# A change to a kernel

A Trainium2 kernel in raw Bass. Each change is traced through the code before it is run; then its result is given, and at the end why.

## The inputs

From the reference program:

~~~python
kernel_name = 'mk_gnn_resnorm_d4_gnn_r8_ad32a9'
~~~

The reference program's inputs, by name, type and shape:

~~~text
x: float32 [6250, 256]
src: int32 [100000]
dst: int32 [100000]
edge_type_8: int32 [100000]
L0_gnn_weight: float32 [8, 256, 256]
L0_gnn_h_bias: float32 [256]
L0_gnn_loop_weight: float32 [256, 256]
L1_gnn_W_l: float32 [256, 256]
L1_gnn_b_l: float32 [256]
L1_gnn_W_r: float32 [256, 256]
L1_gnn_gamma: float32 [256]
L1_gnn_beta: float32 [256]
L2_gnn_W0: float32 [256, 256]
L2_gnn_al0: float32 [4, 64]
L2_gnn_ar0: float32 [4, 64]
L2_gnn_W1: float32 [256, 256]
L2_gnn_al1: float32 [4, 64]
L2_gnn_ar1: float32 [4, 64]
L2_gnn_W2: float32 [256, 256]
L2_gnn_al2: float32 [4, 64]
L2_gnn_ar2: float32 [4, 64]
L3_gnn_W: float32 [256, 256]
~~~

## The kernel

This version passes the check below. Parts that the changes do not touch are left out, as marked.

~~~python
import concourse.bass as bass
from concourse import mybir
from contextlib import ExitStack
FP = mybir.dt.float32
BF = mybir.dt.bfloat16
I32 = mybir.dt.int32
ALU = mybir.AluOpType
ACT = mybir.ActivationFunctionType
AX = mybir.AxisListType
P = 128
N = 6250
E = 100000
D = 256
H = 4
DH = D // H
# ... lines 16 to 22 stand in the diff
CH = -(-T // P)
RING = 32
UG = 16
GV = 3
GRING = GV * UG
S = -(-(T + NB - 1) // RING) * RING
KG = S // UG
assert KG % GV == 1
SC = -(-(S + UG) // P)
SP_ = SC * P
RT = SC * P
NODST = 7000
NF = 5
BIG = 3.0e38
W4 = D + H
LN_EPS = 1e-5
# ... lines 39 to 44 stand in the diff
    def __init__(self, eng, sem, at=0):
        self.eng, self.sem, self.at, self.n = eng, sem, at, 0
    def done(self, ins):
        self.n += 1
        ins.then_inc(self.sem, 1)
    def met(self):
        self.eng.wait_ge(self.sem, self.at + self.n)
    def link(self, ins):
        self.done(ins)
        self.met()
def wait_apart(eng, sem, value, passed):
    eng.wait_ge(sem, value)
    eng.sem_inc(passed, 1)
def build(nc, x, src, dst, etype, w_rel, h_bias, w_loop, w_l, b_l, w_r, gamma, beta,
# ... lines 59 to 61 left out
    def sb(name, shape, dt, c=None):
        return (c or ctx).enter_context(nc.sbuf_tensor(name, shape, dt))
    def sem(name):
        if name not in sems:
            sems[name] = nc.alloc_semaphore(name=name)
        return sems[name]
    tiles_gathered = nc.alloc_semaphore(name="tiles_gathered")
    waits_met = nc.alloc_semaphore(name="waits_met")
    def clear_sems():
        numbers = sorted(s.num for s in sems.values())
        with nc.Block() as block:
            @block.gpsimd
            def _(pool):
                while numbers:
                    lo = hi = numbers.pop(0)
                    while numbers and numbers[0] == hi + 1:
                        hi = numbers.pop(0)
                    pool.sem_clear(range(lo, hi + 1))
        for s in sems.values():
# ... lines 81 to 87 stand in the diff
    cont = sb("cont", [1, SP_ // UG], FP)
    block_of = sb("block_of", [1, S], I32)
    places = sb("places", [1, NBA, 2], I32)
    valid = sb("valid", [P, NBA], FP)
    deg = sb("deg", [P, NBA], FP)
    rdeg = sb("rdeg", [P, NBA], FP)
    dinv = sb("dinv", [P, NBA], FP)
    ident = sb("ident", [P, P], FP)
    iota_f = sb("iota_f", [P, P], FP)
    iota_p = sb("iota_p", [P, 1], FP)
    ones = sb("ones", [P, P], FP)
    eps = sb("eps", [P, 1], FP)
    ps = [ctx.enter_context(nc.psum_tensor(f"ps{i}", [P, 512], FP)) for i in range(8)]
    table0 = nc.dram_tensor("table0", (R * NP, D), FP, kind="Internal").ap()
    tables = [nc.dram_tensor(f"table{i}", (NB * P, W4 if i in (2, 3, 4) else D), FP, kind="Internal").ap()
              for i in range(1, 6)]
    tiles_dram = nc.dram_tensor("tiles_dram", (RT, NF * P), FP, kind="Internal").ap()
    dloc_dram = nc.dram_tensor("dloc_dram", (SP_, P), BF, kind="Internal").ap()
# ... lines 106 to 123 stand in the diff
                nc.gpsimd.memset(dst_i[:, full, :], NODST)
                nc.gpsimd.memset(prev_i[:, full, :], NODST)
# ... lines 126 to 219 stand in the diff
                               allow_small_or_imprecise_dtypes=True)
# ... lines 221 to 241 stand in the diff
                by_inner = lambda a: a[:].unsqueeze(1).to_broadcast([P, NB, NB])
                ch.link(nc.vector.scalar_tensor_tensor(out=key[:], in0=num[:], scalar=64.0, in1=ids[:], op0=ALU.mult,
                                                       op1=ALU.add))
                ch.link(nc.vector.tensor_tensor(less[:], by_inner(key), key[:].unsqueeze(2).to_broadcast([P, NB, NB]),
                                                ALU.is_lt))
# ... lines 247 to 265 left out
                                        step[:].unsqueeze(2).to_broadcast([P, SC, NB]), ALU.is_le)
                ch.link(nc.vector.tensor_tensor(ind0[:], cum0[:].unsqueeze(1).to_broadcast([P, SC, NB]),
                                                step[:].unsqueeze(2).to_broadcast([P, SC, NB]), ALU.is_le))
                nc.vector.tensor_reduce(blk[:], ind[:], op=ALU.add, axis=AX.X)
                ch.link(nc.vector.tensor_tensor(ind0[:], ind0[:], ind[:], ALU.subtract))
# ... lines 271 to 367 stand in the diff
                           places[0:1, bass.ds(i, 1), what:what + 1].rearrange("a o w -> a (o w)"), min_val=0, max_val=top)
        return nc.s_assert_within(r, 0, top, skip_runtime_bounds_check_because=why_place)
    iters = S // RING
    slot_full = [nc.alloc_semaphore(name=f"slot_full{j}") for j in range(GRING)]
    used = [0] * GRING
    def gather_rows(pool, rows, width, table, stage, staged, step_done, u, ring, full):
        nbuf = ring // u
        def batch(i, v):
            pool.wait_ge(staged[v], i * 16 + 16)
            for j in range(v * u, (v + 1) * u):
                wait_apart(pool, step_done, i * ring + (j + 1), waits_met)
                nc.gpsimd.indirect_dma_start(
                    out=rows[:, j, 0:width], out_offset=None, in_=table,
                    in_offset=bass.IndirectOffsetOnAxis(ap=stage[:, j:j + 1], axis=0),
                ).then_inc(full[j], 16)
# ... lines 383 to 396 left out
    def aggregate(name, table, index, with_deg, after, clear):
# ... lines 398 to 403 left out
        hot_ready, step_done, added, counted = (sem(f"{q}_{name}") for q in ("hot", "step", "added", "counted"))
# ... lines 405 to 409 left out
        after.added, after.banks = added, banks
        with nc.Block() as block:
            @block.gpsimd
            def _(pool):
                if with_deg:
                    nc.gpsimd.memset(rows[:, :, D:D + 1], 1.0).then_inc(ones_set, 1)
                pool.sem_inc(step_done, RING)
                gather_rows(pool, rows, D, table, stage, staged, step_done, u8, RING, slot_full)
# ... lines 418 to 472 left out
            def _(act):
                after.act_first(act)
                for i in range(NB):
                    after.act(act, i)
                after.act_last(act)
# ... lines 478 to 497 left out
    def load(name, pairs):
        s = sem(f"load_{name}")
        with nc.Block() as block:
            @block.sync
            def _(sp):
                for out_, in_ in pairs:
# ... lines 504 to 663 stand in the diff
            self.ob_out = [sem(f"ob_out_a0{u}") for u in range(2)]
            self.w = sb("w_a0", [P, 3, 2, D], FP, c)
            self.bias = sb("bias0", [P, D], FP, c)
            self.bl = sb("bl", [P, D], FP, c)
# ... lines 668 to 682 left out
        def load_x(self, act, i):
            u = i % 2
            act.dma_start(self.xi[0:LAST, u, :], x[bass.ds(place_of(act, i, 0, (NB - 1) * P), LAST), :]).then_inc(self.x_in[u], 16)
            act.dma_start(self.xi[LAST:P, u, :], x[bass.ds(place_of(act, i, 1, N - P + LAST), P - LAST), :]).then_inc(self.x_in[u], 16)
        def act_first(self, act):
            for n, a in enumerate((w_loop, w_l, w_r)):
                act.dma_start(self.w[:, n], w_view(a)).then_inc(self.weights, 16)
            act.dma_start(self.bias[:], h_bias.partition_broadcast(P)).then_inc(self.weights, 16)
            act.dma_start(self.bl[:], b_l.partition_broadcast(P)).then_inc(self.weights, 16)
# ... lines 692 to 694 left out
        def act_x(self, act, i):
            act.wait_ge(self.x_turned, i + 1)
            nc.scalar.copy(self.xt[:, 0].rearrange("p h e -> p (h e)"), ps[4][:, 0:2 * P]).then_inc(self.xt_x, 1)
        def act(self, act, i):
            u = i % 2
            act.wait_ge(self.spread, i + 1)
            nc.scalar.activation(self.root[:], self.mv[:, 1:2], ACT.Sqrt, bias=eps[:]).then_inc(self.rooted, 1)
# ... lines 702 to 755 left out
        def turn_x(self, pe, i):
            pe.wait_ge(self.x_in[i % 2], 32 * (i // 2 + 1))
            if i:
                pe.wait_ge(self.xt_c, i)
            nc.tensor.transpose(ps[4][:, 0:P], self.xi[:, i % 2, 0:P], ident[:])
            nc.tensor.transpose(ps[4][:, P:2 * P], self.xi[:, i % 2, P:D], ident[:]).then_inc(self.x_turned, 1)
        def times(self, pe, n, half_of, bank):
            for h in range(2):
                mm = nc.tensor.matmul(bank[:, 0:D], self.xt[:, half_of, h, :], self.w[:, n, h, :], start=h == 0, stop=h == 1)
# ... lines 765 to 810 left out
            def _(act):
                act.wait_ge(s, 2)
                nc.scalar.sqrt(root[:], deg[:]).then_inc(r, 1)
# ... lines 814 to 890 left out
            def _(sp):
                sp.dma_start(gam[:], gamma.partition_broadcast(P)).then_inc(loaded, 16)
                sp.dma_start(bet[:], beta.partition_broadcast(P)).then_inc(loaded, 16)
# ... lines 894 to 909 left out
            def _(act):
                act.wait_ge(s, 4)
                nc.scalar.activation(var[:], var[:], ACT.Sqrt, bias=eps[:]).then_inc(r, 1)
# ... lines 913 to 927 left out
            def _(dve):
                ch = Chain(dve, s)
                for q in range(2):
                    ch.link(nc.vector.tensor_tensor(t[:], w[:, :, 0:D], av[:, q:q + 1, :].to_broadcast([P, 2, D]), ALU.mult))
                    for k in range(2):
                        ch.link(nc.vector.tensor_reduce(w[:, k, D + q * H:D + (q + 1) * H], heads(t[:, k, :]),
                                                        op=ALU.add, axis=AX.X))
        return w
    def first_gat_table(c, gam, bet, w):
        ob = sb("obg0", [P, B, W4], FP, c)
# ... lines 938 to 943 left out
        xt = sb("xt_g0", [P, B, 2, P], FP, c)
# ... lines 945 to 948 left out
        stored = [sem(f"stored_g0{u}") for u in range(B)]
# ... lines 950 to 952 left out
            def _(pool):
                nc.gpsimd.memset(er_all[:, NB:NBA, :], 0.0).then_inc(cleared, 1)
# ... lines 955 to 1052 left out
    LAG = 4
# ... lines 1054 to 1140 left out
            def copy_xt(self, act, i):
                act.wait_ge(self.turned, i + 1)
                if i:
                    act.wait_ge(self.mm_done, i)
                nc.scalar.activation(self.xt[:].rearrange("p h e -> p (h e)"), slot_bank[:, 0:2 * P],
                                     ACT.Relu).then_inc(self.xt_ready, 1)
# ... lines 1147 to 1276 left out
        def copy_xt(self, act, j, bank):
            act.wait_ge(self.turned, j + 1)
            if j >= 2:
                act.wait_ge(self.mm_done, j - 1)
            nc.scalar.copy(self.xt[:, j % 2].rearrange("p h e -> p (h e)"), bank[:, 0:2 * P]).then_inc(self.xt_ready, 1)
# ... lines 1282 to 1295 left out
        def store(self, sp, j):
            to = tables[4][bass.ds(place_of(sp, j, 0, (NB - 1) * P), P), :]
            sp.lower_ap_dma(to)
            sp.wait_ge(self.taken, j + 1)
            sp.dma_start(to, self.ob[:, j % OUTS]).then_inc(self.stored[j % OUTS], 16)
# ... lines 1301 to 1304 left out
        rest = tuple(range(NB - 1 - LAG, NB))
# ... lines 1306 to 1338 left out
    def aggregate_gat(name, table, beside, of_kind):
# ... lines 1340 to 1345 left out
        whole = sb(f"whole_{name}", [1, GV, 2, H, UG + 2], FP, c)
# ... lines 1347 to 1371 left out
        base, full = list(used), slot_full
# ... lines 1373 to 1377 left out
        after = of_kind(c, added, banks, moved)
        R4 = UG * H
        count = ps[7][:, 0:P]
        turned = ps[4]
# ... lines 1382 to 1395 left out
        with nc.Block() as block:
            @block.gpsimd
            def _(pool):
                pool.sem_inc(step_done, GRING)
                gather_rows(pool, rows, W4, table, stage, staged, step_done, UG, GRING, full)
# ... lines 1401 to 1428 left out
            def _(dve):
# ... lines 1430 to 1559 left out
                for k in range(KG):
# ... lines 1561 to 1596 left out
                    for j in range(13, 16):
                        accumulate(k, j, acc[j - 12])
                        if j == 14 and n:
                            first = accs(n, 0)
# ... lines 1601 to 1728 left out
    class AfterA5:
# ... lines 1730 to 1740 left out
        def act(self, act, i):
            u = i % 2
            act.wait_ge(self.spread, i + 1)
            nc.scalar.activation(self.root[:], self.mv[:, 1:2], ACT.Sqrt, bias=eps[:]).then_inc(self.rooted, 1)
            act.wait_ge(self.normed, i + 1)
            act.dma_start(out[bass.ds(place_of(act, i, 1, N - P + LAST), P - LAST), :],
                          self.ob[LAST:P, u]).then_inc(self.tail_out, 16)
            act.wait_ge(self.tail_out, 16 * (i + 1))
            act.dma_start(out[bass.ds(place_of(act, i, 0, (NB - 1) * P), LAST), :],
                          self.ob[0:LAST, u]).then_inc(self.out[u], 16)
# ... lines 1751 to 1753 left out
        def dve(self, dve, i, at):
# ... lines 1755 to 1768 left out
            elif at == 6:
# ... lines 1770 to 1772 left out
                nc.vector.tensor_scalar(self.ob[:, i % 2], here, self.mv[:, 0:1], self.rstd[:], ALU.subtract,
                                        ALU.mult).then_inc(self.normed, 1)
        def pe_first(self, pe):
            pass
# ... lines 1777 to 1805 stand in the diff
    c_row0.close()
    clear_sems()
    degrees()
    c = ExitStack()
    aggregate("a1", tables[0], rows_src, False, AfterA1(c), False)
    c.close()
    clear_sems()
# ... lines 1813 to 1815 left out
def kernel(x, src, dst, edge_type_8, L0_gnn_weight, L0_gnn_h_bias, L0_gnn_loop_weight, L1_gnn_W_l, L1_gnn_b_l,
# ... lines 1817 to 1824 left out
    def given(name, a):
        a = np.ascontiguousarray(a)
        arrays[name] = a
        return nc.dram_tensor(name, a.shape, mb.dt.from_np(a.dtype), kind="ExternalInput").ap()
# ... lines 1829 to 1840 left out
~~~

## The check

Each version is built for the chip and then run in the instruction-level simulator with its race detector on. The run must end, and the outputs must be finite and agree with the reference within bounds. A version can fail by a data race, a semaphore race, a deadlock, NaN or inf, wrong values, a read of memory that it has not written, or a refusal by the build. The simulator fills memory that was never written with NaN and refuses most reads of bytes that still belong to an earlier tile.

## Change 1, to the kernel above

~~~diff
--- before.py
+++ after.py
@@ -16,7 +16,7 @@
 R = 8
 NB = -(-N // P)
 NBA = NB + 1
-NP = NBA * P
+NP = NB * P
 LAST = N - (NB - 1) * P
 T = -(-E // P)
 TAIL = E - (T - 1) * P
@@ -39,6 +39,7 @@
 BN_EPS = 1e-5
 L2_EPS = 1e-12
 HALF = 0.5 ** 0.5
+COUNT_AT, TURNS_AT, ROWS_AFTER, WHOLE_AFTER = 4, 14, 15, 24
 def done_by(i):
     return -(-(i + 1) * (T + NB - 1) // NB)
 class Chain:
@@ -81,7 +82,6 @@
             nc.release_semaphore(s)
         sems.clear()
     cur = sb("cur", [P, NBA, D], FP)
-    agg = sb("agg", [P, NBA, W4], FP)
     rows_src = sb("rows_src", [P, SP_], I32)
     dloc = sb("dloc", [P, SP_], FP)
     mneg = sb("mneg", [P, SP_], FP)
@@ -106,18 +106,52 @@
     marks_dram = nc.dram_tensor("marks_dram", (SP_ * H, 2 * P), BF, kind="Internal").ap()
     whole_dram = nc.dram_tensor("whole_dram", (2, SP_), FP, kind="Internal").ap()
     x2_dram = nc.dram_tensor("x2_dram", (NBA * P, D), FP, kind="Internal").ap()
-    def raw_edges(c):
+    def steps_and_first_table():
+        c = ExitStack()
+        w0 = sb("w0", [P, 2, R * D], FP, c)
+        ob = sb("ob0", [P, 4, R * D], FP, c)
+        xt = sb("xt0", [P, 2, 2, P], FP, c)
         f = sb("fields", [P, SC, NF, P], FP, c)
-        c2 = ExitStack()
-        dst_i = sb("dst_i", [P, SC, P], I32, c2)
-        prev_i = sb("prev_i", [P, SC, P], I32, c2)
-        next_i = sb("next_i", [P, SC, P], I32, c2)
-        src_i = sb("src_i", [P, SC, P], I32, c2)
-        typ_i = sb("typ_i", [P, SC, P], I32, c2)
-        m, ld, st, ch_sem = sem("raw_memset"), sem("raw_loaded"), sem("raw_stored"), sem("raw_chain")
+        dst_i, prev_i, next_i, src_i, typ_i = (sb(f"{q}_i", [P, SC, P], I32, c) for q in ("dst", "prev", "next", "src", "typ"))
+        thr, first, num, zero, cum, cum0, shift, ids, key, rank = (sb(q, [P, NB], FP, c) for q in (
+            "thr", "first", "num", "zero", "cum", "cum0", "shift", "ids", "key", "rank"))
+        cnt = sb("cnt", [P, 2 * NB], FP, c)
+        step, blk, til, blk128, id_of = (sb(q, [P, SC], FP, c) for q in ("step", "blk", "til", "blk128", "id_of"))
+        til_i = sb("til_i", [P, SC], I32, c)
+        ind = sb("ind", [P, SC, NB], FP, c)
+        ind0 = sb("ind0", [P, SC, NB], FP, c)
+        brow = sb("brow", [1, SP_], FP, c)
+        crow = sb("crow", [1, SP_], FP, c)
+        wrow = sb("wrow", [1, 2, SP_], FP, c)
+        ordered = sb("ordered", [P, NBA], FP, c)
+        place_f = sb("place_f", [1, NBA, 2], FP, c)
+        cmp_lo = sb("cmp_lo", [P, NB, CH], FP, c)
+        cmp_hi = sb("cmp_hi", [P, NB, CH], FP, c)
+        less = sb("less", [P, NB, NB], FP, c)
+        at_rank = sb("at_rank", [P, NB, NB], FP, c)
+        d16 = sb("d16", [P, SC, P], BF, c)
+        as_rows = lambda a: a[:].rearrange("p a b -> p (a b)")[:, 0:SC * P].rearrange("p (c e) -> p c e", e=P)
+        ok, mrow = as_rows(at_rank), as_rows(less)
+        marks16 = sb("marks16", [P, SC, 2, P], BF, c)
+        whole = sb("whole", [P, 2, SC], FP, c)
+        (cleared, constants, made, numbered, edges_in, fields_made, tiles_stored, counted, summed, tiles_ready, masked, rows_out,
+         turned_in, copied, packed, whole_out) = (sem(f"{q}_s") for q in (
+             "cleared", "constants", "made", "numbered", "edges_in", "fields_made", "tiles_stored", "counted", "summed",
+             "tiles_ready", "masked", "rows_out", "turned_in", "copied", "packed", "whole_out"))
+        x_turned, xt_ready, mm_done, taken = (sem(f"{q}_l0") for q in ("x_turned", "xt", "mm", "taken"))
+        groups = (0, 4, 12, NB)
+        x_in = [sem(f"x_in_l0{q}") for q in range(3)]
+        w_in = [sem(f"w_in_l0{n}") for n in range(4)]
+        stored = [sem(f"stored_l0{u}") for u in range(4)]
+        gth = tiles_gathered
         full = CH - 1
         rest = T - 1 - full * P
         e0 = full * P * P
+        assert SC == CH
+        t0 = table0.rearrange("(r n) d -> n r d", r=R)
+        def load_x(eng, q):
+            lo, hi = groups[q], min(groups[q + 1], NB - 1)
+            eng.dma_start(cur[:, lo:hi, :], x[lo * P:hi * P, :].rearrange("(b p) d -> p b d", p=P)).then_inc(x_in[q], 16)
         with nc.Block() as block:
             @block.gpsimd
             def _(pool):
@@ -126,94 +160,18 @@
                 nc.gpsimd.memset(prev_i[0:1, 0, 0:1], -1)
                 nc.gpsimd.memset(next_i[:, full, :], NODST)
                 nc.gpsimd.memset(src_i[:, full, :], 0)
-                nc.gpsimd.memset(typ_i[:, full, :], 0)
+                nc.gpsimd.memset(typ_i[:, full, :], 0).then_inc(cleared, 1)
                 nc.gpsimd.memset(ident[:], 0.0)
+                nc.gpsimd.memset(cur[:, NB - 1:NBA, :], 0.0)
                 nc.gpsimd.memset(ones[:], 1.0)
-                nc.gpsimd.memset(eps[:], LN_EPS).then_inc(m, 1)
-                pool.wait_ge(m, 1)
+                nc.gpsimd.memset(eps[:], LN_EPS).then_inc(constants, 1)
+                pool.wait_ge(constants, 1)
                 nc.gpsimd.affine_select(out=ident[:], in_=ident[:], compare_op=ALU.not_equal, fill=1.0,
                                         base=0, pattern=[[-1, P]], channel_multiplier=1)
                 nc.gpsimd.iota(iota_f[:], [[1, P]], base=0, channel_multiplier=0,
                                allow_small_or_imprecise_dtypes=True)
                 nc.gpsimd.iota(iota_p[:], [[0, 1]], base=0, channel_multiplier=1,
-                               allow_small_or_imprecise_dtypes=True)
-            @block.sync
-            def _(sp):
-                sp.wait_ge(m, 1)
-                n = 0
-                for tile, a in ((dst_i, dst), (src_i, src), (typ_i, etype)):
-                    sp.dma_start(tile[:, 0:full, :], a[0:e0].rearrange("(c p e) -> p c e", p=P, e=P)).then_inc(ld, 16)
-                    sp.dma_start(tile[0:rest, full, :], a[e0:e0 + rest * P].rearrange("(p e) -> p e", e=P)).then_inc(ld, 16)
-                    sp.dma_start(tile[rest:rest + 1, full, 0:TAIL],
-                                 a[E - TAIL:E].rearrange("(p e) -> p e", p=1)).then_inc(ld, 16)
-                    n += 48
-                sp.dma_start(prev_i[:, 1:full, :], dst[P * P - 1:e0 - 1].rearrange("(c p e) -> p c e", p=P, e=P)).then_inc(ld, 16)
-                sp.dma_start(prev_i[1:P, 0, :], dst[P - 1:P * P - 1].rearrange("(p e) -> p e", e=P)).then_inc(ld, 16)
-                sp.dma_start(prev_i[0:1, 0, 1:P], dst[0:P - 1].rearrange("(p e) -> p e", p=1)).then_inc(ld, 16)
-                sp.dma_start(prev_i[0:rest, full, :], dst[e0 - 1:e0 - 1 + rest * P].rearrange("(p e) -> p e", e=P)).then_inc(ld, 16)
-                sp.dma_start(prev_i[rest:rest + 1, full, 0:TAIL],
-                             dst[E - TAIL - 1:E - 1].rearrange("(p e) -> p e", p=1)).then_inc(ld, 16)
-                sp.dma_start(next_i[:, 0:full, :], dst[1:e0 + 1].rearrange("(c p e) -> p c e", p=P, e=P)).then_inc(ld, 16)
-                sp.dma_start(next_i[0:rest, full, :], dst[e0 + 1:e0 + 1 + rest * P].rearrange("(p e) -> p e", e=P)).then_inc(ld, 16)
-                sp.dma_start(next_i[rest:rest + 1, full, 0:TAIL - 1],
-                             dst[E - TAIL + 1:E].rearrange("(p e) -> p e", p=1)).then_inc(ld, 16)
-                n += 16 * 8
-                sp.wait_ge(ld, n)
-        assert SC == CH
-        with nc.Block() as block:
-            @block.vector
-            def _(dve):
-                ch = Chain(dve, ch_sem)
-                nc.vector.tensor_copy(f[:, :, 0, :], dst_i[:])
-                nc.vector.tensor_copy(f[:, :, 1, :], src_i[:])
-                ch.link(nc.vector.tensor_copy(f[:, :, 2, :], typ_i[:]))
-                ch.link(nc.vector.scalar_tensor_tensor(out=f[:, :, 2, :], in0=f[:, :, 2, :], scalar=float(NP),
-                                                       in1=f[:, :, 1, :], op0=ALU.mult, op1=ALU.add))
-                nc.vector.tensor_tensor(f[:, :, 3, :], dst_i[:], prev_i[:], ALU.not_equal)
-                ch.link(nc.vector.tensor_tensor(f[:, :, 4, :], dst_i[:], next_i[:], ALU.not_equal))
-        with nc.Block() as block:
-            @block.sync
-            def _(sp):
-                sp.dma_start(tiles_dram.rearrange("(c p) w -> p c w", p=P),
-                             f[:].rearrange("p c f e -> p c (f e)")).then_inc(st, 16)
-                sp.wait_ge(st, 16)
-        c2.close()
-        return f
-    def make_steps(c, f):
-        thr = sb("thr", [P, NB], FP, c)
-        cnt = sb("cnt", [P, 2 * NB], FP, c)
-        first = sb("first", [P, NB], FP, c)
-        num = sb("num", [P, NB], FP, c)
-        zero = sb("zero", [P, NB], FP, c)
-        cum = sb("cum", [P, NB], FP, c)
-        cum0 = sb("cum0", [P, NB], FP, c)
-        shift = sb("shift", [P, NB], FP, c)
-        step = sb("step", [P, SC], FP, c)
-        ind = sb("ind", [P, SC, NB], FP, c)
-        ind0 = sb("ind0", [P, SC, NB], FP, c)
-        blk = sb("blk", [P, SC], FP, c)
-        til = sb("til", [P, SC], FP, c)
-        til_i = sb("til_i", [P, SC], I32, c)
-        blk128 = sb("blk128", [P, SC], FP, c)
-        brow = sb("brow", [1, SP_], FP, c)
-        crow = sb("crow", [1, SP_], FP, c)
-        wrow = sb("wrow", [1, 2, SP_], FP, c)
-        ids = sb("ids", [P, NB], FP, c)
-        key = sb("key", [P, NB], FP, c)
-        rank = sb("rank", [P, NB], FP, c)
-        ordered = sb("ordered", [P, NBA], FP, c)
-        place_f = sb("place_f", [1, NBA, 2], FP, c)
-        id_of = sb("id_of", [P, SC], FP, c)
-        c2 = ExitStack()
-        cmp_lo = sb("cmp_lo", [P, NB, CH], FP, c2)
-        cmp_hi = sb("cmp_hi", [P, NB, CH], FP, c2)
-        less = sb("less", [P, NB, NB], FP, c2)
-        at_rank = sb("at_rank", [P, NB, NB], FP, c2)
-        a_s, b_s, g_s, t_s = sem("steps_thr"), sem("steps_cmp"), sem("steps_sum"), sem("steps_tiles")
-        ch_sem = sem("steps_chain")
-        with nc.Block() as block:
-            @block.gpsimd
-            def _(pool):
+                               allow_small_or_imprecise_dtypes=True).then_inc(made, 1)
                 nc.gpsimd.iota(thr[:], [[P, NB]], base=0, channel_multiplier=0,
                                allow_small_or_imprecise_dtypes=True)
                 nc.gpsimd.iota(step[:], [[P, SC]], base=0, channel_multiplier=1,
@@ -221,21 +179,76 @@
                 nc.gpsimd.iota(ids[:], [[1, NB]], base=0, channel_multiplier=0,
                                allow_small_or_imprecise_dtypes=True)
                 nc.gpsimd.memset(ordered[:], float(NB))
-                nc.gpsimd.memset(zero[:], 0.0).then_inc(a_s, 1)
+                nc.gpsimd.memset(zero[:], 0.0).then_inc(numbered, 1)
+                pool.wait_ge(tiles_ready, 1)
+                pool.wait_ge(tiles_stored, 16)
+                for k in range(SC):
+                    nc.gpsimd.indirect_dma_start(
+                        out=f[:, k, :, :].rearrange("p f e -> p (f e)"), out_offset=None, in_=tiles_dram,
+                        in_offset=bass.IndirectOffsetOnAxis(ap=til_i[:, k:k + 1], axis=0)).then_inc(gth, 16)
+            @block.sync
+            def _(sp):
+                sp.wait_ge(cleared, 1)
+                for tile, a in ((dst_i, dst), (src_i, src), (typ_i, etype)):
+                    sp.dma_start(tile[:, 0:full, :], a[0:e0].rearrange("(c p e) -> p c e", p=P, e=P)).then_inc(edges_in, 16)
+                    sp.dma_start(tile[0:rest, full, :], a[e0:e0 + rest * P].rearrange("(p e) -> p e", e=P)).then_inc(edges_in, 16)
+                    sp.dma_start(tile[rest:rest + 1, full, 0:TAIL],
+                                 a[E - TAIL:E].rearrange("(p e) -> p e", p=1)).then_inc(edges_in, 16)
+                sp.dma_start(prev_i[:, 1:full, :], dst[P * P - 1:e0 - 1].rearrange("(c p e) -> p c e", p=P, e=P)).then_inc(edges_in, 16)
+                sp.dma_start(prev_i[1:P, 0, :], dst[P - 1:P * P - 1].rearrange("(p e) -> p e", e=P)).then_inc(edges_in, 16)
+                sp.dma_start(prev_i[0:1, 0, 1:P], dst[0:P - 1].rearrange("(p e) -> p e", p=1)).then_inc(edges_in, 16)
+                sp.dma_start(prev_i[0:rest, full, :], dst[e0 - 1:e0 - 1 + rest * P].rearrange("(p e) -> p e", e=P)).then_inc(edges_in, 16)
+                sp.dma_start(prev_i[rest:rest + 1, full, 0:TAIL],
+                             dst[E - TAIL - 1:E - 1].rearrange("(p e) -> p e", p=1)).then_inc(edges_in, 16)
+                sp.dma_start(next_i[:, 0:full, :], dst[1:e0 + 1].rearrange("(c p e) -> p c e", p=P, e=P)).then_inc(edges_in, 16)
+                sp.dma_start(next_i[0:rest, full, :], dst[e0 + 1:e0 + 1 + rest * P].rearrange("(p e) -> p e", e=P)).then_inc(edges_in, 16)
+                sp.dma_start(next_i[rest:rest + 1, full, 0:TAIL - 1],
+                             dst[E - TAIL + 1:E].rearrange("(p e) -> p e", p=1)).then_inc(edges_in, 16)
+                load_x(sp, 1)
+                sp.wait_ge(fields_made, 3)
+                sp.dma_start(tiles_dram.rearrange("(c p) w -> p c w", p=P),
+                             f[:].rearrange("p c f e -> p c (f e)")).then_inc(tiles_stored, 16)
+                load_x(sp, 2)
+                sp.wait_ge(constants, 1)
+                sp.dma_start(cur[0:LAST, NB - 1, :], x[(NB - 1) * P:N, :]).then_inc(x_in[2], 16)
+                for i in range(NB):
+                    sp.wait_ge(taken, 4 * i + 4)
+                    sp.dma_start(t0[i * P:(i + 1) * P, :, :], ob[:, i % 4].rearrange("p (r d) -> p r d", r=R)).then_inc(stored[i % 4], 16)
+                    if i == ROWS_AFTER:
+                        sp.wait_ge(masked, 1)
+                        sp.dma_start(dloc_dram.rearrange("(c p) e -> p c e", p=P), d16[:]).then_inc(rows_out, 16)
+                        by_step = marks_dram.rearrange("(c p h) e -> h p c e", p=P, h=H)
+                        for h in range(H):
+                            sp.dma_start(by_step[h], marks16[:].rearrange("p c q e -> p c (q e)")).then_inc(rows_out, 16)
+                    if i == WHOLE_AFTER:
+                        sp.wait_ge(packed, 1)
+                        sp.dma_start(whole_dram.rearrange("(o q) e -> o q e", o=1), wrow[:]).then_inc(whole_out, 16)
+                for u in range(4):
+                    sp.wait_ge(stored[u], 16 * -(-(NB - u) // 4))
+                sp.wait_ge(rows_out, 16 * (1 + H))
+                sp.wait_ge(whole_out, 16)
             @block.vector
             def _(dve):
-                ch = Chain(dve, ch_sem)
-                dve.wait_ge(a_s, 1)
+                ch = Chain(dve, fields_made)
+                dve.wait_ge(edges_in, 16 * 17)
+                nc.vector.tensor_copy(f[:, :, 0, :], dst_i[:])
+                nc.vector.tensor_copy(f[:, :, 1, :], src_i[:])
+                ch.link(nc.vector.tensor_copy(f[:, :, 2, :], typ_i[:]))
+                ch.done(nc.vector.scalar_tensor_tensor(out=f[:, :, 2, :], in0=f[:, :, 2, :], scalar=float(NP),
+                                                       in1=f[:, :, 1, :], op0=ALU.mult, op1=ALU.add))
+                nc.vector.tensor_tensor(f[:, :, 3, :], dst_i[:], prev_i[:], ALU.not_equal)
+                ch.done(nc.vector.tensor_tensor(f[:, :, 4, :], dst_i[:], next_i[:], ALU.not_equal))
+                ch = Chain(dve, sem("steps_chain"))
+                dve.wait_ge(numbered, 1)
                 nc.vector.tensor_tensor(cmp_hi[:], f[:, 0:CH, 0, P - 1:P].rearrange("p c o -> p o c").to_broadcast([P, NB, CH]),
                                         thr[:].unsqueeze(2).to_broadcast([P, NB, CH]), ALU.is_lt)
                 ch.link(nc.vector.tensor_scalar(num[:], thr[:], float(P), None, ALU.add))
                 ch.link(nc.vector.tensor_tensor(cmp_lo[:], f[:, 0:CH, 0, 0:1].rearrange("p c o -> p o c").to_broadcast([P, NB, CH]),
                                                 num[:].unsqueeze(2).to_broadcast([P, NB, CH]), ALU.is_lt))
                 nc.vector.tensor_reduce(cnt[:, 0:NB], cmp_hi[:], op=ALU.add, axis=AX.X)
-                ch.link(nc.vector.tensor_reduce(cnt[:, NB:2 * NB], cmp_lo[:], op=ALU.add, axis=AX.X))
-                nc.vector.tensor_copy(first[:], zero[:]).then_inc(b_s, 1)
-                dve.wait_ge(g_s, 1)
-                ch.link(nc.vector.tensor_copy(cnt[:], ps[0][:, 0:2 * NB]))
+                nc.vector.tensor_reduce(cnt[:, NB:2 * NB], cmp_lo[:], op=ALU.add, axis=AX.X).then_inc(counted, 1)
+                dve.wait_ge(summed, 1)
+                ch.link(nc.vector.tensor_copy(cnt[:], ps[6][:, 0:2 * NB]))
                 ch.link(nc.vector.tensor_copy(first[:], cnt[:, 0:NB]))
                 ch.link(nc.vector.tensor_tensor(num[:], cnt[:, NB:2 * NB], first[:], ALU.subtract))
                 ch.link(nc.vector.tensor_scalar(num[:], num[:], 1.0, None, ALU.max))
@@ -271,97 +284,106 @@
                 ch.link(nc.vector.tensor_tensor(ind[:], ind0[:], shift[:].unsqueeze(1).to_broadcast([P, SC, NB]), ALU.mult))
                 ch.link(nc.vector.tensor_reduce(til[:], ind[:], op=ALU.add, axis=AX.X))
                 ch.link(nc.vector.tensor_tensor(til[:], til[:], step[:], ALU.add))
+                nc.vector.tensor_copy(til_i[:], til[:]).then_inc(tiles_ready, 1)
                 ch.link(nc.vector.tensor_tensor(ind0[:], ind0[:], ordered[:, 0:NB].unsqueeze(1).to_broadcast([P, SC, NB]),
                                                 ALU.mult))
                 ch.link(nc.vector.tensor_reduce(id_of[:], ind0[:], op=ALU.add, axis=AX.X))
-                nc.vector.tensor_scalar(blk128[:], id_of[:], float(P), None, ALU.mult)
-                nc.vector.tensor_copy(til_i[:], til[:]).then_inc(t_s, 1)
+                ch.link(nc.vector.tensor_scalar(blk128[:], id_of[:], float(P), None, ALU.mult))
+                ch = Chain(dve, sem("rows_chain"))
+                dve.wait_ge(gth, 16 * SC)
+                d = f[:, :, 0, :]
+                ch.link(nc.vector.tensor_tensor(d, d, blk128[:].unsqueeze(2).to_broadcast([P, SC, P]), ALU.subtract))
+                ch.link(nc.vector.tensor_scalar(ok, d, 0.0, None, ALU.is_ge))
+                ch.link(nc.vector.scalar_tensor_tensor(out=ok, in0=d, scalar=float(P), in1=ok,
+                                                       op0=ALU.is_lt, op1=ALU.mult))
+                ch.link(nc.vector.scalar_tensor_tensor(out=d, in0=d, scalar=1.0, in1=ok, op0=ALU.add, op1=ALU.mult))
+                ch.link(nc.vector.tensor_scalar(d, d, -1.0, None, ALU.add))
+                nc.vector.tensor_copy(d16[:], d)
+                nc.vector.tensor_scalar(mrow, ok, BIG, -BIG, ALU.mult, ALU.add)
+                ch.link(nc.vector.tensor_tensor(f[:, :, 3, :], f[:, :, 3, :], ok, ALU.mult))
+                nc.vector.tensor_tensor(f[:, :, 4, :], f[:, :, 4, :], ok, ALU.mult)
+                ch.link(nc.vector.tensor_tensor(ok, ok, f[:, :, 3, :], ALU.subtract))
+                nc.vector.tensor_scalar(marks16[:, :, 0, :], f[:, :, 3, :], -BIG, None, ALU.mult)
+                nc.vector.tensor_scalar(marks16[:, :, 1, :], f[:, :, 4, :], -BIG, None, ALU.mult)
+                nc.vector.tensor_reduce(whole[:, 0, :], f[:, :, 3, :], op=ALU.max, axis=AX.X)
+                ch.link(nc.vector.tensor_reduce(whole[:, 1, :], f[:, :, 4, :], op=ALU.max, axis=AX.X))
+                nc.vector.tensor_scalar(whole[:], whole[:], -BIG, None, ALU.mult).then_inc(masked, 1)
+                for k in range(SC):
+                    col = slice(k * P, (k + 1) * P)
+                    dve.wait_ge(turned_in, k + 1)
+                    nc.vector.tensor_copy(dloc[:, col], ps[6][:, 0:P])
+                    nc.vector.tensor_copy(mneg[:, col], ps[6][:, P:2 * P])
+                    nc.vector.tensor_copy(rows_src[:, col], ps[6][:, 2 * P:3 * P])
+                    nc.vector.tensor_copy(row0[:, col], ps[6][:, 3 * P:4 * P])
+                    nc.vector.tensor_copy(crow[:, col], ps[7][0:1, 0:P])
+                    nc.vector.tensor_copy(wrow[:, :, col], ps[7][0:1, P:3 * P].rearrange("o (q e) -> o q e", q=2))
+                    nc.vector.tensor_copy(brow[:, col], ps[7][0:1, 3 * P:4 * P]).then_inc(copied, 1)
+                dve.wait_ge(copied, SC)
+                nc.vector.tensor_copy(cont[:], crow[:].rearrange("o (k u) -> o u k", u=UG)[:, 0])
+                nc.vector.tensor_copy(block_of[:], brow[:, 0:S]).then_inc(packed, 1)
+            @block.scalar
+            def _(act):
+                load_x(act, 0)
+                for r in range(R):
+                    act.dma_start(w0[:, :, r * D:(r + 1) * D], w_view(w_rel[r])).then_inc(w_in[r // 2], 16)
+                def copy_xt(i):
+                    act.wait_ge(x_turned, i + 1)
+                    nc.scalar.copy(xt[:, i % 2].rearrange("p h e -> p (h e)"), ps[4 + i % 2][:, 0:2 * P]).then_inc(xt_ready, 1)
+                copy_xt(0)
+                for i in range(NB):
+                    for n in range(4):
+                        act.wait_ge(mm_done, 4 * i + n + 1)
+                        if n == 0 and i >= 4:
+                            act.wait_ge(stored[i % 4], 16 * (i // 4))
+                        nc.scalar.copy(ob[:, i % 4, n * 512:(n + 1) * 512], ps[n][:, 0:512]).then_inc(taken, 1)
+                        if n == 0 and i + 1 < NB:
+                            copy_xt(i + 1)
             @block.tensor
             def _(pe):
-                pe.wait_ge(b_s, 1)
-                nc.tensor.matmul(ps[0][:, 0:2 * NB], ones[:], cnt[:], start=True, stop=True).then_inc(g_s, 1)
-        c2.close()
-        sf = f
-        ok = sb("ok", [P, SC, P], FP, c)
-        d16 = sb("d16", [P, SC, P], BF, c)
-        mrow = sb("mrow", [P, SC, P], FP, c)
-        marks16 = sb("marks16", [P, SC, 2, P], BF, c)
-        whole = sb("whole", [P, 2, SC], FP, c)
-        gth, cal, st = tiles_gathered, sem("steps_rows"), sem("steps_stored")
-        with nc.Block() as block:
-            @block.gpsimd
-            def _(pool):
-                for k in range(SC):
-                    nc.gpsimd.indirect_dma_start(
-                        out=sf[:, k, :, :].rearrange("p f e -> p (f e)"), out_offset=None, in_=tiles_dram,
-                        in_offset=bass.IndirectOffsetOnAxis(ap=til_i[:, k:k + 1], axis=0)).then_inc(gth, 16)
-                pool.wait_ge(gth, 16 * SC)
-        ch2 = sem("rows_chain")
-        with nc.Block() as block:
-            @block.vector
-            def _(dve):
-                ch = Chain(dve, ch2)
-                d = sf[:, :, 0, :]
-                ch.link(nc.vector.tensor_tensor(d, d, blk128[:].unsqueeze(2).to_broadcast([P, SC, P]), ALU.subtract))
-                ch.link(nc.vector.tensor_scalar(ok[:], d, 0.0, None, ALU.is_ge))
-                ch.link(nc.vector.scalar_tensor_tensor(out=ok[:], in0=d, scalar=float(P), in1=ok[:],
-                                                       op0=ALU.is_lt, op1=ALU.mult))
-                ch.link(nc.vector.scalar_tensor_tensor(out=d, in0=d, scalar=1.0, in1=ok[:], op0=ALU.add, op1=ALU.mult))
-                ch.link(nc.vector.tensor_scalar(d, d, -1.0, None, ALU.add))
-                nc.vector.tensor_copy(d16[:], d)
-                nc.vector.tensor_scalar(mrow[:], ok[:], BIG, -BIG, ALU.mult, ALU.add)
-                ch.link(nc.vector.tensor_tensor(sf[:, :, 3, :], sf[:, :, 3, :], ok[:], ALU.mult))
-                nc.vector.tensor_tensor(sf[:, :, 4, :], sf[:, :, 4, :], ok[:], ALU.mult)
-                ch.link(nc.vector.tensor_tensor(ok[:], ok[:], sf[:, :, 3, :], ALU.subtract))
-                nc.vector.tensor_scalar(marks16[:, :, 0, :], sf[:, :, 3, :], -BIG, None, ALU.mult)
-                nc.vector.tensor_scalar(marks16[:, :, 1, :], sf[:, :, 4, :], -BIG, None, ALU.mult)
-                nc.vector.tensor_reduce(whole[:, 0, :], sf[:, :, 3, :], op=ALU.max, axis=AX.X)
-                ch.link(nc.vector.tensor_reduce(whole[:, 1, :], sf[:, :, 4, :], op=ALU.max, axis=AX.X))
-                nc.vector.tensor_scalar(whole[:], whole[:], -BIG, None, ALU.mult).then_inc(cal, 1)
-            @block.sync
-            def _(sp):
-                sp.wait_ge(cal, 1)
-                sp.dma_start(dloc_dram.rearrange("(c p) e -> p c e", p=P), d16[:]).then_inc(st, 16)
-                by_step = marks_dram.rearrange("(c p h) e -> h p c e", p=P, h=H)
-                for h in range(H):
-                    sp.dma_start(by_step[h], marks16[:].rearrange("p c q e -> p c (q e)")).then_inc(st, 16)
-                sp.wait_ge(st, 16 * (1 + H))
-        tr, cp = sem("turned"), sem("turned_copied")
-        with nc.Block() as block:
-            @block.tensor
-            def _(pe):
-                for k in range(SC):
+                def turn_x(i):
+                    for q in range(3):
+                        if i == groups[q]:
+                            pe.wait_ge(x_in[q], 32 if q == 2 else 16)
+                    if i >= 2:
+                        pe.wait_ge(xt_ready, i - 1)
+                    to = ps[4 + i % 2]
+                    nc.tensor.transpose(to[:, 0:P], cur[:, i, 0:P], ident[:])
+                    nc.tensor.transpose(to[:, P:2 * P], cur[:, i, P:D], ident[:]).then_inc(x_turned, 1)
+                def count_steps():
+                    pe.wait_ge(counted, 1)
+                    nc.tensor.matmul(ps[6][:, 0:2 * NB], ones[:], cnt[:], start=True, stop=True).then_inc(summed, 1)
+                def turn_steps(k):
                     if k:
-                        pe.wait_ge(cp, 2 * k)
-                    for j, a in enumerate((sf[:, k, 0, :], mrow[:, k, :], sf[:, k, 1, :], sf[:, k, 2, :])):
-                        nc.tensor.transpose(ps[j][:, 0:P], a, ident[:]).then_inc(tr, 1)
-                    nc.tensor.transpose(ps[4][:, 0:P], ok[:, k, :], ident[:])
+                        pe.wait_ge(copied, k)
+                    else:
+                        pe.wait_ge(masked, 1)
+                    for j, a in enumerate((f[:, k, 0, :], mrow[:, k, :], f[:, k, 1, :], f[:, k, 2, :])):
+                        nc.tensor.transpose(ps[6][:, j * P:(j + 1) * P], a, ident[:])
+                    nc.tensor.transpose(ps[7][:, 0:P], ok[:, k, :], ident[:])
                     for q in range(2):
-                        nc.tensor.transpose(ps[6][0:1, q * P:(q + 1) * P], whole[:, q, k:k + 1], ident[:])
-                    nc.tensor.transpose(ps[5][0:1, 0:P], blk[:, k:k + 1], ident[:]).then_inc(tr, 1)
-            @block.vector
-            def _(dve):
-                for k in range(SC):
-                    col = slice(k * P, (k + 1) * P)
-                    dve.wait_ge(tr, 5 * k + 5)
-                    nc.vector.tensor_copy(dloc[:, col], ps[0][:, 0:P])
-                    nc.vector.tensor_copy(mneg[:, col], ps[1][:, 0:P])
-                    nc.vector.tensor_copy(rows_src[:, col], ps[2][:, 0:P])
-                    nc.vector.tensor_copy(row0[:, col], ps[3][:, 0:P])
-                    nc.vector.tensor_copy(crow[:, col], ps[4][0:1, 0:P])
-                    nc.vector.tensor_copy(wrow[:, :, col], ps[6][0:1, 0:2 * P].rearrange("o (q e) -> o q e", q=2))
-                    nc.vector.tensor_copy(brow[:, col], ps[5][0:1, 0:P]).then_inc(cp, 2)
-        ch3, wst = sem("pack_chain"), sem("whole_stored")
-        with nc.Block() as block:
-            @block.vector
-            def _(dve):
-                ch = Chain(dve, ch3)
-                nc.vector.tensor_copy(cont[:], crow[:].rearrange("o (k u) -> o u k", u=UG)[:, 0])
-                ch.link(nc.vector.tensor_copy(block_of[:], brow[:, 0:S]))
-            @block.sync
-            def _(sp):
-                sp.dma_start(whole_dram.rearrange("(o q) e -> o q e", o=1), wrow[:]).then_inc(wst, 16)
-                sp.wait_ge(wst, 16)
+                        nc.tensor.transpose(ps[7][0:1, (q + 1) * P:(q + 2) * P], whole[:, q, k:k + 1], ident[:])
+                    nc.tensor.transpose(ps[7][0:1, 3 * P:4 * P], blk[:, k:k + 1], ident[:]).then_inc(turned_in, 1)
+                pe.wait_ge(made, 1)
+                turn_x(0)
+                turn_x(1)
+                for i in range(NB):
+                    if i == COUNT_AT:
+                        count_steps()
+                    elif 0 <= i - TURNS_AT < SC:
+                        turn_steps(i - TURNS_AT)
+                    pe.wait_ge(xt_ready, i + 1)
+                    for n in range(4):
+                        if i == 0:
+                            pe.wait_ge(w_in[n], 32)
+                        else:
+                            pe.wait_ge(taken, 4 * (i - 1) + n + 1)
+                        for h in range(2):
+                            mm = nc.tensor.matmul(ps[n][:, 0:512], xt[:, i % 2, h, :], w0[:, h, n * 512:(n + 1) * 512],
+                                                  start=h == 0, stop=h == 1)
+                        mm.then_inc(mm_done, 1)
+                    if i + 2 < NB:
+                        turn_x(i + 2)
+        c.close()
     why_place = "make_steps places blocks at their first rows, and their last rows inside the output"
     def place_of(eng, i, what, top):
         r = eng.value_load(places[0:1, i, what:what + 1] if isinstance(i, int) else
@@ -504,160 +526,8 @@
                     sp.dma_start(out_, in_).then_inc(s, 16)
                 sp.wait_ge(s, 16 * len(pairs))
     B = 4
-    def side_by_side(eng, early, late, ahead=2):
-        whole = (NBA - ahead) // B
-        for i in range(ahead):
-            early(i, i % B)
-        with eng.Fori(0, whole) as it:
-            for u in range(B):
-                early(it * B + (u + ahead), (u + ahead) % B)
-                late(it * B + u, u)
-        for i in range(whole * B, NBA):
-            if i + ahead < NBA:
-                early(i + ahead, (i + ahead) % B)
-            late(i, i % B)
-    def project(name, weights, widths, fill, fill_links, on_act, on_dve, dve_links=0, ob=None, table=None, keep=False,
-                act_copy=None, act_after=None):
-        c = ExitStack()
-        act_copy = act_copy or nc.scalar.copy
-        nb = sb(f"nb_{name}", [P, B, D], FP, c)
-        xt = sb(f"xt_{name}", [P, B, 2, P], FP, c)
-        filled, turned, xt_ready, mm_done = (sem(f"{q}_{name}") for q in ("filled", "turned", "xt", "mm"))
-        taken_a, taken_d, kept, ob_free = (sem(f"{q}_{name}") for q in ("takena", "takend", "kept", "obfree"))
-        fch, dch = sem(f"fillchain_{name}"), sem(f"takechain_{name}")
-        after_done = sem(f"after_{name}")
-        stored = [sem(f"stored_{name}{u}") for u in range(B)]
-        nt, la, ld = len(widths), len(on_act), len(on_dve)
-        sets = B if nt == 1 else 1
-        pst = ps[nt * sets:][:B]
-        if len(pst) < B:
-            pst = pst[:2]
-        start = [sum(widths[:n]) for n in range(nt)]
-        def bank(u, n):
-            return ps[(u % sets) * nt + n]
-        def take(eng, i, u, tiles, taken, links=0):
-            if not tiles:
-                return
-            if ob is not None:
-                eng.wait_ge(ob_free, i + 1)
-            ch = Chain(eng, dch, i * links)
-            for n, f in tiles.items():
-                eng.wait_ge(mm_done, i * nt + (B * nt + n + 1))
-                f(ch, i, u, bank(u, n)[:, 0:widths[n]]).then_inc(taken, 1)
-            assert ch.n == links
-        with nc.Block() as block:
-            @block.vector
-            def _(dve):
-                def early(i, u):
-                    dve.wait_ge(turned, i + 1)
-                    if keep:
-                        dve.wait_ge(kept, i + 1)
-                    ch = Chain(dve, fch, i * fill_links)
-                    fill(ch, i, nb[:, u, :]).then_inc(filled, 1)
-                    assert ch.n == fill_links
-                side_by_side(dve, early, lambda i, u: take(dve, i, u, on_dve, taken_d, dve_links), ahead=3)
-            @block.scalar
-            def _(act):
-                act.sem_inc(turned, B)
-                act.sem_inc(xt_ready, B)
-                act.sem_inc(mm_done, B * nt)
-                if keep:
-                    act.sem_inc(kept, B)
-                if la:
-                    act.sem_inc(taken_a, sets * la)
-                if ld:
-                    act.sem_inc(taken_d, sets * ld)
-                if ob is not None:
-                    act.sem_inc(ob_free, B)
-                if act_after:
-                    act.sem_inc(after_done, B)
-                def early(i, u):
-                    act.wait_ge(turned, i + (B + 1))
-                    act.wait_ge(mm_done, i * nt + nt)
-                    act_copy(xt[:, u, :, :].rearrange("p h e -> p (h e)"),
-                             pst[u % len(pst)][:, 0:2 * P]).then_inc(xt_ready, 1)
-                    if keep:
-                        act_copy(cur[:, bass.ds(i, 1), :].rearrange("p o w -> p (o w)"),
-                                 nb[:, u, :]).then_inc(kept, 1)
-                def late(i, u):
-                    take(act, i, u, on_act, taken_a)
-                    if act_after:
-                        act.wait_ge(taken_d, i * ld + (sets + 1) * ld)
-                        act.wait_ge(after_done, i + 1)
-                        act_after(i, u).then_inc(after_done, 1)
-                side_by_side(act, early, late)
-            @block.tensor
-            def _(pe):
-                def early(i, u):
-                    to = pst[u % len(pst)]
-                    pe.wait_ge(filled, i + 1)
-                    pe.wait_ge(xt_ready, i + (B + 1 - len(pst)))
-                    nc.tensor.transpose(to[:, 0:P], nb[:, u, 0:P], ident[:])
-                    nc.tensor.transpose(to[:, P:2 * P], nb[:, u, P:D], ident[:]).then_inc(turned, 1)
-                def late(i, u):
-                    pe.wait_ge(xt_ready, i + (B + 1))
-                    for n in range(nt):
-                        if n in on_act:
-                            pe.wait_ge(taken_a, i * la + (list(on_act).index(n) + 1))
-                        else:
-                            pe.wait_ge(taken_d, i * ld + (list(on_dve).index(n) + 1))
-                        for h in range(2):
-                            mm = nc.tensor.matmul(bank(u, n)[:, 0:widths[n]], xt[:, u, h, :],
-                                                  weights[:, h, start[n]:start[n] + widths[n]],
-                                                  start=h == 0, stop=h == 1)
-                        mm.then_inc(mm_done, 1)
-                side_by_side(pe, early, late)
-            @block.sync
-            def _(sp):
-                if ob is None:
-                    return
-                def store(it, u):
-                    i = it * B + u
-                    to = table(sp, i)
-                    sp.lower_ap_dma(to)
-                    if la:
-                        wait_apart(sp, taken_a, i * la + (sets + 1) * la, waits_met)
-                    if ld:
-                        sp.wait_ge(taken_d, i * ld + (sets + 1) * ld)
-                    sp.dma_start(to, ob[:, u]).then_inc(stored[u], 16)
-                def done(it, u):
-                    sp.wait_ge(stored[u], it * 16 + 16)
-                    sp.sem_inc(ob_free, 1)
-                for u in range(B):
-                    store(0, u)
-                    if u >= 2:
-                        done(0, u - 2)
-                with sp.Fori(1, NBA // B) as it:
-                    for u in range(B):
-                        store(it, u)
-                        if u >= 2:
-                            done(it, u - 2)
-                        else:
-                            done(it - 1, u + 2)
-                for u in range(NBA % B):
-                    store(NBA // B, u)
-                for u in range(B):
-                    sp.wait_ge(stored[u], 16 * (NBA // B + (u < NBA % B)))
-        c.close()
-    def blk1(a, i):
-        return a[:, bass.ds(i, 1), 0:D].rearrange("p o w -> p (o w)")
-    def copied(ch, i, nb):
-        return nc.vector.tensor_copy(nb, blk1(cur, i))
     def w_view(w):
         return w.rearrange("(h p) n -> p h n", p=P)
-    def layer0():
-        ob = sb("ob0", [P, B, R * D], FP, c0)
-        with nc.Block() as block:
-            @block.sync
-            def _(sp):
-                sp.wait_ge(x_loaded, 16 * (2 + R))
-        def to_ob(eng_copy, n):
-            return lambda ch, i, u, b: eng_copy(ob[:, u, n * 512:(n + 1) * 512], b)
-        t0 = table0.rearrange("(r n) d -> n r d", r=R)
-        project("l0", w0, [512] * 4, copied, 0,
-                {0: to_ob(nc.scalar.copy, 0), 1: to_ob(nc.scalar.copy, 1), 2: to_ob(nc.scalar.copy, 2)},
-                {3: to_ob(nc.vector.tensor_copy, 3)},
-                ob=ob, table=lambda sp, i: t0[bass.ds(i * P, P), :, :])
     class AfterA0:
         def __init__(self, c):
             self.x_in = [sem(f"x_in_a0{u}") for u in range(2)]
@@ -1777,29 +1647,10 @@
         def pe(self, pe, i, at):
             pass
     c_row0 = ExitStack()
-    row0 = sb("row0", [P, SP_], I32, c_row0)
-    c0 = ExitStack()
-    w0 = sb("w0", [P, 2, R * D], FP, c0)
-    x_loaded = nc.alloc_semaphore(name="x_loaded")
-    zero = sem("cur_cleared")
-    with nc.Block() as block:
-        @block.gpsimd
-        def _(pool):
-            nc.gpsimd.memset(cur[:, NB - 1:NBA, :], 0.0).then_inc(zero, 1)
-        @block.scalar
-        def _(act):
-            act.wait_ge(zero, 1)
-            for to, of in [(cur[:, 0:NB - 1, :], x[0:(NB - 1) * P, :].rearrange("(b p) d -> p b d", p=P)),
-                           (cur[0:LAST, NB - 1, :], x[(NB - 1) * P:N, :])] + [
-                               (w0[:, :, r * D:(r + 1) * D], w_view(w_rel[r])) for r in range(R)]:
-                act.dma_start(to, of).then_inc(x_loaded, 16)
-    c = ExitStack()
-    make_steps(c, raw_edges(c))
-    c.close()
+    row0 = c_row0.enter_context(nc.sbuf_tensor("row0", [P, SP_], I32, side="right"))
+    steps_and_first_table()
     clear_sems()
-    layer0()
-    c0.close()
-    clear_sems()
+    agg = sb("agg", [P, NBA, W4], FP)
     c = ExitStack()
     aggregate("a0", table0, row0, True, AfterA0(c), True)
     c.close()
~~~

### Trace

1. Hunks in order.
- `NP = NB * P` alters table0's size and the row index.
- Four placement constants are added.
- `agg` leaves the early allocations.
- `raw_edges` and `make_steps` merge into `steps_and_first_table`, one Block on five engines with PSUM banks 0-7 and about thirty semaphores.
- `project`, `side_by_side`, `blk1`, `copied` and `layer0` go.
- At the end, `row0` is placed on the right side, and `agg` is allocated after `clear_sems()`.

2. Sizes: NB=49, NBA=50, T=782, CH=7, S=832, SC=7, SP_=896, LAST=106. `assert SC == CH` holds. NP=6272; the view `(r n) d -> n r d` has n=6272, and stores i=0..48 cover it exactly. The index is `typ*NP + src` with src below 6250; padding src and typ are memset to 0. Every gathered row is therefore written. Other users of NP, if any, are left out.

3. Does SBUF hold it? Per partition, the scoped bytes are:
- w0 16384, ob 32768, xt 2048, f 17920, five int tiles 17920: 87040.
- Ten [P,NB] 1960, cnt 392, five [P,SC] 140, til_i 28, ind pair 2744: 92304.
- brow, crow, wrow 14336; ordered and place_f 600; cmp pair 2744; less and at_rank 19208; d16 1792; marks16 3584; whole 56: 134624.

Persistent: cur 51200, three index rows 10752, cont 224, block_of 3328, places 400, four of 200 800, ident, iota_f and ones 1536, iota_p and eps 8, er_all 800, er3 1200, row0 3584: 73832. The sum is 208456 against about 212,800 usable, about 4,300 bytes free. Rounding small tiles to 32 bytes costs a few hundred. It fits, and `agg` (52000) could not have stayed, which explains its move.

4. Pool start. `cleared` rides on the last int memset, `constants` on eps after the `cur` memset, and `made` on iota_p. By the Trainium skill's GPSIMD page, each core works through instructions in order and an instruction completes when all eight cores are done, so a later completion covers earlier memsets. affine_select has its own wait on `constants`. SP waits `cleared` before loading int tiles and `constants` before `cur[0:LAST, NB-1, :]`. The early x loads touch blocks 0..47; the memset touches 48..49. No overlap.

5. `edges_in`: 3*3 + 5 + 3 = 17 DMAs, and DVE waits `16 * 17`, the full total. Uncovered padding was memset first. Coverage of prev_i: chunk 0 by element, row and the -1; chunks 1..5; chunk 6 by memset and loads. All bytes have a writer.

6. `fields_made`: link makes 1 and waits; two `done` calls reach 3. SP waits 3 before storing f. The scalar_tensor_tensor reads fields 1 and 2 after the met link. cmp_hi reads only field 0, copied before that link. Gathers overwrite f after `tiles_ready` and `tiles_stored` 16: the first follows DVE's cmp reads, the second follows SP's read of f. til was linked before til_i is copied, so Pool's offsets are final. DVE waits 112 on gth, which is the total of seven gathers, so no partial count can pass.

7. Removed `first`/`zero` seeding: is `first` still written? `tensor_copy(first[:], cnt[:, 0:NB])` follows `summed`. cnt is overwritten only after the matmul that reads it has completed. `counted` is on the second reduce, and both cmp inputs were linked. Bank 6 is read by DVE, and its next PE write waits for `masked`, much later in DVE's order.

8. Overlays: `ok` and `mrow` are 896 columns inside at_rank and less (2401 columns). They are written after the gth wait, after the rank chain, whose middle lines are left out; later DVE links follow it. The masked chain links each ok update before its reader, and the ok subtraction comes after a link that covers mrow's read.

9. PE loop against ACT. Initially turn_x(0) and turn_x(1) fill banks 4 and 5; copy_xt(0) makes xt_ready 1. At i=0 each n waits w_in[n] 32, two DMAs covering its 512 columns. ACT takes n=0, then copy_xt(1). turn_x(2) needs xt_ready 1, so bank 4 has been read. At i=1, xt_ready 2 came after mm_done 1, which PE reached without it. Middle, i=20: copy_xt(21) overwrites xt slot 1 after mm_done 81, past matmuls of i=19 (80). Bank n waits taken 4*19+n+1. Last, i=48: no further turn; mm_done 196, taken 196. No bank is written while read.

10. ob slots: ACT at i=4 waits stored[0] at 16, at i=48 waits 192, after 12 stores in slot 0. SP stores after taken 4i+4. Final counts: ceil(49/4)=13 for u=0, 12 for the rest; both match the trips.

11. Can the engines cycle? PE at i=2 turns block 4, needing x_in[1], issued before SP's `fields_made` wait. Turning block 12 at i=10 needs x_in[2] 32, issued after fields_made 3, which needs no PE. PE at i=4 waits `counted`, from edges only. PE at i=14 waits `masked`, which needs `summed` (i=4), tiles_stored and gathers. SP meanwhile waits taken for i=14 at worst; its waits for `masked` at 15 and `packed` at 24 come after PE's turns 14..20 start. `packed` needs copied 7, from PE at i=20, and that i's blocks need only stores up to 16. No cycle.

12. Banks 6 and 7 in the turns: four transposes fill 512 columns of bank 6; bank 7 gets [P,P] plus three one-row outputs. By the PSUM page, a `first_mm` clears bits, not data, so packed non-accumulating transposes keep their values. k=0 waits masked, k>0 waits copied k; `copied` is on DVE's last of seven reads. `turned_in` is on PE's last transpose, and matmuls complete in order. PE writes elsewhere use banks 0-5, so no conflict. The closing `dve.wait_ge(copied, SC)` orders crow and brow before packing, and wrow precedes packed's instruction.

13. Names: `w_view` is still defined in build before the call; row0 is bound before it; agg is bound before aggregate runs. Uses of `blk1` or `side_by_side` in omitted lines cannot be seen. agg now occupies bytes used by earlier tiles; a0 is called with the same clear=True as before, and its writer is left out. Since agg was never written between its old allocation and a0 in any printed line, the move drops no initialisation. row0 on the right side stays apart from agg and is closed after a0.

14. Block exit: SP waits every store of ob, rows_out 80 and whole_out 16; x_in, w_in, edges_in, tiles_stored and gth are all waited, so `clear_sems()` meets no pending increment.

15. No fault stands. The riskiest access is the gather into f while SP stores it and DVE compares it, closed by `pool.wait_ge(tiles_stored, 16)` with `pool.wait_ge(tiles_ready, 1)`. Residual doubt lies in the space margin and omitted uses of removed helpers. The forecast is a pass.

Verdict before the run: it passes the check (chance of passing: 83 in 100).

### Result

The version passed the check. It also gave the right result on a Trainium2 chip.

## Why change 1 passed

A near version failed with a semaphore race:

~~~text
SemaphoreRace: PE (I-954) waits for semaphore $166 w_in_l0 >= 32, which can be met by Activation (I-401) (incremented it to 16), Activation (I-402) (incremented it to 32) and also by Activation (I-407) (incremented it to 112), Activation (I-408) (incremented it to 128): on hardware the wait may pass after either.
~~~

From that version to this one:

~~~diff
--- before.py
+++ after.py
@@ -139,7 +139,8 @@
              "cleared", "constants", "made", "numbered", "edges_in", "fields_made", "tiles_stored", "counted", "summed",
              "tiles_ready", "masked", "rows_out", "turned_in", "copied", "packed", "whole_out"))
-        w_in, x_turned, xt_ready, mm_done, taken = (sem(f"{q}_l0") for q in ("w_in", "x_turned", "xt", "mm", "taken"))
+        x_turned, xt_ready, mm_done, taken = (sem(f"{q}_l0") for q in ("x_turned", "xt", "mm", "taken"))
         groups = (0, 4, 12, NB)
         x_in = [sem(f"x_in_l0{q}") for q in range(3)]
+        w_in = [sem(f"w_in_l0{n}") for n in range(4)]
         stored = [sem(f"stored_l0{u}") for u in range(4)]
         gth = tiles_gathered
@@ -325,5 +326,5 @@
                 load_x(act, 0)
                 for r in range(R):
-                    act.dma_start(w0[:, :, r * D:(r + 1) * D], w_view(w_rel[r])).then_inc(w_in, 16)
+                    act.dma_start(w0[:, :, r * D:(r + 1) * D], w_view(w_rel[r])).then_inc(w_in[r // 2], 16)
                 def copy_xt(i):
                     act.wait_ge(x_turned, i + 1)
@@ -374,5 +375,5 @@
                     for n in range(4):
                         if i == 0:
-                            pe.wait_ge(w_in, 32 * (n + 1))
+                            pe.wait_ge(w_in[n], 32)
                         else:
                             pe.wait_ge(taken, 4 * (i - 1) + n + 1)
~~~

The easiest break is PE's first trip, where it reads `w0` while eight weight loads issued by Activation may still be in flight. `pe.wait_ge(w_in[n], 32)` keeps it right. The loads increment `w_in[r // 2]`, so each semaphore gets exactly two DMAs, 2 × 16 = 32, and these are the two that write the 512 columns that matmul n reads. No proper subset of those increments reaches 32.

The near version put all eight loads on one `w_in` and waited `32 * (n + 1)`. The message shows the n = 0 wait (>= 32): I-401 and I-402 can meet it, but so can I-407 and I-408, although their increments bring the total to 112 and 128 in the order listed.

The rule comes from the message. The Trainium skill's DMA page agrees: a DMA runs on up to 16 engines that finish independently, so when DMAs in flight share a semaphore, a later one's early increments can fill an earlier one's count. With one semaphore, PE could read weight columns that had not landed; no chip run of the near version is shown.

The trace in hindsight. The forecast was right. Step 9 decided it: "each n waits w_in[n] 32, two DMAs covering its 512 columns" recounts correctly. It never asked whether other increments could meet that wait, so the semaphore-race risk closed without its reason; step 5 and step 6 did use a full-total argument for `edges_in` and `gth`.

Step 12 has "PE writes elsewhere use banks 0-5": `count_steps` also writes `ps[6]`; step 7 had already ordered that through `masked`. Step 11 says that `counted` comes "from edges only": DVE also waits for `numbered` before those compares, but Pool raises it without PE, so no cycle follows. The byte sums recount: 134624 + 73832 = 208456.

Step 3's rounding cost is a guess; step 8 rests on an omitted rank chain and step 13 on omitted uses. The pass settles the space margin and the removed helpers for the build.

To carry over. When loads move into the Block that consumes them, check each DMA wait that is passed while other DMAs counting on the same semaphore may be in flight. The awaited value should be the full total of all DMAs that can have been issued on that semaphore by then, leaving out any whose increments are ordered after the counted ones, with the writers of the bytes read next among those counted.
